# Earlier index refresh and one-hot prefetch on the Vector engine, with the table-rounding prologue interleaved into the first block's lookups

A Trainium2 kernel in raw Bass, reviewed for correctness before it was run.

## The reference

~~~python
import numpy as np
import jax
import jax.numpy as jnp
def _softmax(x, axis=-1):
    return jax.nn.softmax(x, axis=axis)
def _gelu(x):
    return jax.nn.gelu(x, approximate=True)
def _silu(x):
    return jax.nn.silu(x)
def _sigmoid(x):
    return jax.nn.sigmoid(x)
def _layernorm(x, axis=-1, eps=1e-05):
    m = jnp.mean(x, axis=axis, keepdims=True)
    v = jnp.var(x, axis=axis, keepdims=True)
    return (x - m) / jnp.sqrt(v + eps)
def _scatter_add(tgt, idx, src, axis=0):
    return tgt.at[idx].add(src)
def _segment_sum(src, seg, n):
    return jax.ops.segment_sum(src, seg, n)
kernel_name = 'mk_dlrm_tower_d1_rec_r8_3367c5'
def setup_inputs(seed: int=0):
    np.random.seed(seed)
    _w = jnp.asarray
    def _rec_inputs():
        import jax
        import jax.numpy as jnp
        _tk = jax.random.key(seed)
        dense_ctx = jax.random.normal(jax.random.fold_in(_tk, 190), (2048, 16), jnp.float32)
        ids = jnp.stack([jax.random.randint(jax.random.fold_in(_tk, 200 + f), (2048,), 0, v, jnp.int32) for f, v in enumerate([1250, 12500, 12500, 1000, 1000, 1000, 125000, 1000, 1250, 12500, 12500, 1250, 12500, 1000, 1250, 1250, 1250, 12500, 12500, 1000, 1000, 1000, 1250, 12500, 1250, 1250, 1250, 1250, 1250, 1000, 1250, 1250])], axis=1)
        tbl_0 = 0.05 * jax.random.normal(jax.random.fold_in(_tk, 500 + 0), (1250, 128), jnp.float32)
        tbl_1 = 0.05 * jax.random.normal(jax.random.fold_in(_tk, 500 + 1), (12500, 128), jnp.float32)
        tbl_2 = 0.05 * jax.random.normal(jax.random.fold_in(_tk, 500 + 2), (12500, 128), jnp.float32)
        tbl_3 = 0.05 * jax.random.normal(jax.random.fold_in(_tk, 500 + 3), (1000, 128), jnp.float32)
        tbl_4 = 0.05 * jax.random.normal(jax.random.fold_in(_tk, 500 + 4), (1000, 128), jnp.float32)
        tbl_5 = 0.05 * jax.random.normal(jax.random.fold_in(_tk, 500 + 5), (1000, 128), jnp.float32)
        tbl_6 = 0.05 * jax.random.normal(jax.random.fold_in(_tk, 500 + 6), (125000, 128), jnp.float32)
        tbl_7 = 0.05 * jax.random.normal(jax.random.fold_in(_tk, 500 + 7), (1000, 128), jnp.float32)
        tbl_8 = 0.05 * jax.random.normal(jax.random.fold_in(_tk, 500 + 8), (1250, 128), jnp.float32)
        tbl_9 = 0.05 * jax.random.normal(jax.random.fold_in(_tk, 500 + 9), (12500, 128), jnp.float32)
        tbl_10 = 0.05 * jax.random.normal(jax.random.fold_in(_tk, 500 + 10), (12500, 128), jnp.float32)
        tbl_11 = 0.05 * jax.random.normal(jax.random.fold_in(_tk, 500 + 11), (1250, 128), jnp.float32)
        tbl_12 = 0.05 * jax.random.normal(jax.random.fold_in(_tk, 500 + 12), (12500, 128), jnp.float32)
        tbl_13 = 0.05 * jax.random.normal(jax.random.fold_in(_tk, 500 + 13), (1000, 128), jnp.float32)
        tbl_14 = 0.05 * jax.random.normal(jax.random.fold_in(_tk, 500 + 14), (1250, 128), jnp.float32)
        tbl_15 = 0.05 * jax.random.normal(jax.random.fold_in(_tk, 500 + 15), (1250, 128), jnp.float32)
        tbl_16 = 0.05 * jax.random.normal(jax.random.fold_in(_tk, 500 + 16), (1250, 128), jnp.float32)
        tbl_17 = 0.05 * jax.random.normal(jax.random.fold_in(_tk, 500 + 17), (12500, 128), jnp.float32)
        tbl_18 = 0.05 * jax.random.normal(jax.random.fold_in(_tk, 500 + 18), (12500, 128), jnp.float32)
        tbl_19 = 0.05 * jax.random.normal(jax.random.fold_in(_tk, 500 + 19), (1000, 128), jnp.float32)
        tbl_20 = 0.05 * jax.random.normal(jax.random.fold_in(_tk, 500 + 20), (1000, 128), jnp.float32)
        tbl_21 = 0.05 * jax.random.normal(jax.random.fold_in(_tk, 500 + 21), (1000, 128), jnp.float32)
        tbl_22 = 0.05 * jax.random.normal(jax.random.fold_in(_tk, 500 + 22), (1250, 128), jnp.float32)
        tbl_23 = 0.05 * jax.random.normal(jax.random.fold_in(_tk, 500 + 23), (12500, 128), jnp.float32)
        tbl_24 = 0.05 * jax.random.normal(jax.random.fold_in(_tk, 500 + 24), (1250, 128), jnp.float32)
        tbl_25 = 0.05 * jax.random.normal(jax.random.fold_in(_tk, 500 + 25), (1250, 128), jnp.float32)
        tbl_26 = 0.05 * jax.random.normal(jax.random.fold_in(_tk, 500 + 26), (1250, 128), jnp.float32)
        tbl_27 = 0.05 * jax.random.normal(jax.random.fold_in(_tk, 500 + 27), (1250, 128), jnp.float32)
        tbl_28 = 0.05 * jax.random.normal(jax.random.fold_in(_tk, 500 + 28), (1250, 128), jnp.float32)
        tbl_29 = 0.05 * jax.random.normal(jax.random.fold_in(_tk, 500 + 29), (1000, 128), jnp.float32)
        tbl_30 = 0.05 * jax.random.normal(jax.random.fold_in(_tk, 500 + 30), (1250, 128), jnp.float32)
        tbl_31 = 0.05 * jax.random.normal(jax.random.fold_in(_tk, 500 + 31), (1250, 128), jnp.float32)
        _rk = jax.random.fold_in(_tk, 7)
        W_top1 = 0.0441942 * jax.random.normal(jax.random.fold_in(_tk, 801), (512, 512), jnp.float32)
        W_top2 = 0.0441942 * jax.random.normal(jax.random.fold_in(_tk, 802), (512, 256), jnp.float32)
        W_top3 = 0.0625 * jax.random.normal(jax.random.fold_in(_tk, 803), (256, 1), jnp.float32)
        b_top1 = jnp.zeros((512,), jnp.float32)
        b_top2 = jnp.zeros((256,), jnp.float32)
        return (dense_ctx, ids, tbl_0, tbl_1, tbl_2, tbl_3, tbl_4, tbl_5, tbl_6, tbl_7, tbl_8, tbl_9, tbl_10, tbl_11, tbl_12, tbl_13, tbl_14, tbl_15, tbl_16, tbl_17, tbl_18, tbl_19, tbl_20, tbl_21, tbl_22, tbl_23, tbl_24, tbl_25, tbl_26, tbl_27, tbl_28, tbl_29, tbl_30, tbl_31, W_top1, b_top1, W_top2, b_top2, W_top3)
    dense_ctx, ids, tbl_0, tbl_1, tbl_2, tbl_3, tbl_4, tbl_5, tbl_6, tbl_7, tbl_8, tbl_9, tbl_10, tbl_11, tbl_12, tbl_13, tbl_14, tbl_15, tbl_16, tbl_17, tbl_18, tbl_19, tbl_20, tbl_21, tbl_22, tbl_23, tbl_24, tbl_25, tbl_26, tbl_27, tbl_28, tbl_29, tbl_30, tbl_31, W_top1, b_top1, W_top2, b_top2, W_top3 = _rec_inputs()
    def _L0_rec_setup():
        import jax, jax.numpy as jnp
        import numpy as np
        N_FEATS = 32
        EMBED_D = 128
        BATCH = 2048
        SELF_INTERACTION = False
        key = jax.random.key(seed)
        x = jax.random.normal(key, (BATCH, N_FEATS, EMBED_D), dtype=jnp.float32)
        return {'x': x}
    _L0_rec_all = _L0_rec_setup()
    _L0_rec_in = {k: v for k, v in _L0_rec_all.items() if k in ()}
    del _L0_rec_all
    return {'dense_ctx': dense_ctx, 'ids': ids, 'tbl_0': tbl_0, 'tbl_1': tbl_1, 'tbl_2': tbl_2, 'tbl_3': tbl_3, 'tbl_4': tbl_4, 'tbl_5': tbl_5, 'tbl_6': tbl_6, 'tbl_7': tbl_7, 'tbl_8': tbl_8, 'tbl_9': tbl_9, 'tbl_10': tbl_10, 'tbl_11': tbl_11, 'tbl_12': tbl_12, 'tbl_13': tbl_13, 'tbl_14': tbl_14, 'tbl_15': tbl_15, 'tbl_16': tbl_16, 'tbl_17': tbl_17, 'tbl_18': tbl_18, 'tbl_19': tbl_19, 'tbl_20': tbl_20, 'tbl_21': tbl_21, 'tbl_22': tbl_22, 'tbl_23': tbl_23, 'tbl_24': tbl_24, 'tbl_25': tbl_25, 'tbl_26': tbl_26, 'tbl_27': tbl_27, 'tbl_28': tbl_28, 'tbl_29': tbl_29, 'tbl_30': tbl_30, 'tbl_31': tbl_31, 'W_top1': W_top1, 'b_top1': b_top1, 'W_top2': W_top2, 'b_top2': b_top2, 'W_top3': W_top3}
def reference(dense_ctx, ids, tbl_0, tbl_1, tbl_2, tbl_3, tbl_4, tbl_5, tbl_6, tbl_7, tbl_8, tbl_9, tbl_10, tbl_11, tbl_12, tbl_13, tbl_14, tbl_15, tbl_16, tbl_17, tbl_18, tbl_19, tbl_20, tbl_21, tbl_22, tbl_23, tbl_24, tbl_25, tbl_26, tbl_27, tbl_28, tbl_29, tbl_30, tbl_31, W_top1, b_top1, W_top2, b_top2, W_top3):
    import jax
    import jax.numpy as jnp
    def _L0_rec_ref(x):
        import jax, jax.numpy as jnp
        import numpy as np
        N_FEATS = 32
        EMBED_D = 128
        BATCH = 2048
        SELF_INTERACTION = False
        B, N, D = x.shape
        dot = jnp.einsum('bnd,bmd->bnm', x, x)
        k = 0 if SELF_INTERACTION else 1
        iu, ju = jnp.triu_indices(N, k=k)
        flat = dot[:, iu, ju]
        return flat
    e = jnp.stack([tbl_0[ids[:, 0]], tbl_1[ids[:, 1]], tbl_2[ids[:, 2]], tbl_3[ids[:, 3]], tbl_4[ids[:, 4]], tbl_5[ids[:, 5]], tbl_6[ids[:, 6]], tbl_7[ids[:, 7]], tbl_8[ids[:, 8]], tbl_9[ids[:, 9]], tbl_10[ids[:, 10]], tbl_11[ids[:, 11]], tbl_12[ids[:, 12]], tbl_13[ids[:, 13]], tbl_14[ids[:, 14]], tbl_15[ids[:, 15]], tbl_16[ids[:, 16]], tbl_17[ids[:, 17]], tbl_18[ids[:, 18]], tbl_19[ids[:, 19]], tbl_20[ids[:, 20]], tbl_21[ids[:, 21]], tbl_22[ids[:, 22]], tbl_23[ids[:, 23]], tbl_24[ids[:, 24]], tbl_25[ids[:, 25]], tbl_26[ids[:, 26]], tbl_27[ids[:, 27]], tbl_28[ids[:, 28]], tbl_29[ids[:, 29]], tbl_30[ids[:, 30]], tbl_31[ids[:, 31]]], axis=1)
    z = _L0_rec_ref(e)
    z = z.reshape(z.shape[0], -1)
    h = jnp.concatenate([z, dense_ctx], axis=1)
    h = jnp.maximum(h @ W_top1 + b_top1, 0.0)
    h = jnp.maximum(h @ W_top2 + b_top2, 0.0)
    y = h @ W_top3
    return y
_drawn_inputs = setup_inputs
def setup_inputs(seed=0):
    import zlib
    import numpy as np
    out = dict(_drawn_inputs(seed))
    spreads = {'b_top1': (0.0, 0.1), 'b_top2': (0.0, 0.1)}
    factors = {}
    for name, (base, spread) in spreads.items():
        noise = np.random.default_rng([zlib.crc32(name.encode()), seed]).standard_normal(out[name].shape)
        drawn = base * np.exp(spread * noise) if base else spread * noise
        out[name] = jnp.asarray(drawn.astype(out[name].dtype))
    for name, factor in factors.items():
        out[name] = (out[name] * factor).astype(out[name].dtype)
    return out
~~~

## The kernel before

This version passed the check below.

~~~python
from contextlib import ExitStack
import concourse.bass as bass
from concourse import mybir
F32 = mybir.dt.float32
F16 = mybir.dt.float16
F32R = mybir.dt.float32r
I32 = mybir.dt.int32
ALU = mybir.AluOpType
ACT = mybir.ActivationFunctionType
P = 128
BATCH = 2048
FEATS = 32
DENSE = 16
TILES = BATCH // P
BLOCK_TILES = 2
BLOCKS = TILES // BLOCK_TILES
BS = BLOCK_TILES * P
LAST = BLOCKS - 1
FIRST_TILE = slice(0, P)
SECOND_TILE = slice(P, BS)
GROUP = 4
LOOKED = (3, 4, 5, 7, 13, 19, 20, 21, 29, 0)
CHUNKS = (8,) * 9 + (10,)
RP = 125
MAX_CHUNKS = max(CHUNKS)
GATHERED = tuple(f for f in range(FEATS) if f not in LOOKED)
ORDER = GATHERED + LOOKED
NG = len(GATHERED)
NL = len(LOOKED)
RING = 3
RAW = 3
FIRST_TURNS = 4
GROUPS = -(-NG // GROUP)
CHUNK_AT = [sum(CHUNKS[:j]) for j in range(NL + 1)]
SLOT_CHUNKS = [max(CHUNKS[j::RING]) for j in range(RING)]
SLOT_AT = [sum(SLOT_CHUNKS[:j]) for j in range(RING + 1)]
ALIKE = [(j, j + CHUNKS.count(CHUNKS[j])) for j in range(NL) if j == 0 or CHUNKS[j] != CHUNKS[j - 1]]
LOOKED_BANKS = -(-NL // 2)
QUADS = 4
QT = P // QUADS
PLANES = 6
WHOLE = ((0, 32, 26, 6, 0),
         (1, 32, 20, 6, 0),
         (2, 32, 0, 6, 0),
         (3, 32, 6, 2, 0))
ON_TOP = ((0, 1, 1, 1, 5),
          (1, 8, 2, 6, 0),
          (2, 20, 14, 6, 0),
          (3, 14, 8, 6, 0))
DENSE_AT = (3, 16, 2)
H1 = 512
H2 = 256
C1 = H1 // P
C2 = H2 // P
SECOND_TURNS = C1 - (GROUPS - FIRST_TURNS)
assert SECOND_TURNS + 4 == GROUPS
DMA = 16
def group(g):
    return range(g * GROUP, min((g + 1) * GROUP, NG))
def turns_after_lookup(j):
    return [j // 2] if j % 2 == 1 and j // 2 < FIRST_TURNS else []
def turns_after_chunk(c):
    return ((0, FIRST_TURNS + c),) if FIRST_TURNS + c < GROUPS else ((1, FIRST_TURNS + c - GROUPS),)
def build(nc, ids, lookup_ids, lookup_counts, row_counts, first_rows, tables, dense, eye, w1, b1, w2, b2, w3, out):
    with ExitStack() as ctx:
        def sb(name, shape, dt=F32):
            return ctx.enter_context(nc.sbuf_tensor(name, shape, dt))
        def pb(name, shape):
            return ctx.enter_context(nc.psum_tensor(name, shape, F32))
        def sem(name):
            return ctx.enter_context(nc.semaphore(name))
        ids_sb = sb("ids_sb", [P, TILES, FEATS], I32)
        counts_sb = sb("counts_sb", [P, 2, FEATS])
        rows_all = sb("rows_all", [P, TILES, FEATS], I32)
        rows = [sb(f"rows{h}", [P, FEATS], I32) for h in range(2)]
        gathered = sb("gathered", [P, 2, NG, P])
        lookup_counts_sb = sb("lookup_counts_sb", [BLOCKS * NL, 2])
        lookup_row = sb("lookup_row", [BLOCKS * NL, BS], F16)
        lookup_rows = nc.dram_tensor("lookup_rows", (BLOCKS, NL * BS), F16).ap()
        row_sb = sb("row_sb", [P, NL, BS], F16)
        first_rows_sb = sb("first_rows_sb", [P, len(ALIKE)])
        onehot = sb("onehot", [P, SLOT_AT[RING], BS], F32R)
        high = sb("high", [P, CHUNK_AT[NL] * P], F32R)
        low = sb("low", [P, CHUNK_AT[NL] * P], F32R)
        embT = sb("embT", [P, BS, FEATS])
        pairs = sb("pairs", [P, PLANES, BS])
        lookup_sb = pairs[0:BLOCKS * NL, 0, :].bitcast(I32)
        lookup_wrapped = pairs[0:BLOCKS * NL, 1, :]
        wrapped = pairs[:, 2:4, :].rearrange("p r b -> p (r b)").rearrange("p (t f) -> p t f", f=FEATS)
        eye_sb = sb("eye_sb", [P, P])
        w1_place = sb("w1_place", [P, RAW * MAX_CHUNKS * P])
        w1_sb = w1_place[:, 0:PLANES * H1].rearrange("p (r n) -> p r n", r=PLANES)
        raw = w1_place[0:RP].rearrange("p (s n) -> p s n", s=RAW)
        w2_sb = sb("w2_sb", [P, C1, H2])
        w3_sb = sb("w3_sb", [P, C2])
        b1_sb = sb("b1_sb", [P, C1])
        b2_sb = sb("b2_sb", [P, C2])
        h1T = sb("h1T", [P, C1, BS])
        h2T = sb("h2T", [P, C2, BS])
        y_sb = sb("y_sb", [P, TILES])
        dots = pb("dots", [P, QT, FEATS])
        trans = [pb(f"trans{k}", [P, GROUP, P]) for k in range(2)]
        hidden = [pb(f"hidden{k}", [P, H1]) for k in range(2)]
        looked = [pb(f"looked{k}", [P, 2, BS]) for k in range(2)]
        y_ps = hidden[0][:, BS:BS + BLOCK_TILES]
        ids_loaded = sem("ids_loaded")
        lookup_ids_loaded = sem("lookup_ids_loaded")
        index_step = sem("index_step")
        rows_ready = sem("rows_ready")
        lookup_step = sem("lookup_step")
        lookup_stored = sem("lookup_stored")
        row_loaded = sem("row_loaded")
        rows_shifted = sem("rows_shifted")
        first_rows_loaded = sem("first_rows_loaded")
        raw_loaded = [sem(f"raw_loaded{k}") for k in range(RAW)]
        high_done = sem("high_done")
        low_done = sem("low_done")
        onehot_ready = sem("onehot_ready")
        lookups = sem("lookups")
        looked_free = sem("looked_free")
        admitted = sem("admitted")
        eye_loaded = sem("eye_loaded")
        dense_in = sem("dense_in")
        weights_loaded = sem("weights_loaded")
        got = [[sem(f"got{h}_{q}") for q in range(GROUPS)] for h in range(2)]
        turned = sem("turned")
        trans_free = sem("trans_free")
        dotted = sem("dotted")
        whole_dve = sem("whole_dve")
        whole_act = sem("whole_act")
        pairs_dve = sem("pairs_dve")
        pairs_act = sem("pairs_act")
        layer_out = sem("layer_out")
        relu_done = sem("relu_done")
        y_out = sem("y_out")
        y_moved = sem("y_moved")
        stored = sem("stored")
        def move_dots(copy, h, quads, parts):
            for s in quads:
                for c, n, m, cols, r in parts:
                    inst = copy(
                        pairs[32 * c:32 * c + n, r:r + cols, h * P + s * QT:h * P + (s + 1) * QT].rearrange(
                            "p r t -> p t r"),
                        dots[32 * s:32 * s + n, :, m:m + cols])
            return inst
        block = ctx.enter_context(nc.Block())
        @block.sync
        def _(sp):
            sp.dma_start(ids_sb[:], ids.rearrange("(p t) f -> p t f", t=TILES)).then_inc(ids_loaded, DMA)
            sp.dma_start(lookup_sb, lookup_ids).then_inc(lookup_ids_loaded, DMA)
            for j, f in enumerate(LOOKED):
                if j >= RAW:
                    sp.wait_ge(low_done, j - RAW + 1)
                src = tables[f].rearrange("(p c) d -> p (c d)", c=CHUNKS[j])
                for p0, p1 in ((0, RP // 16 * 16), (RP // 16 * 16, RP)):
                    sp.dma_start(raw[p0:p1, j % RAW, 0:CHUNKS[j] * P], src[p0:p1, :]).then_inc(raw_loaded[j % RAW], DMA)
            sp.wait_ge(low_done, NL)
            for dst, src in ((w1_sb, w1), (w2_sb[:], w2), (w3_sb[:], w3), (b1_sb[:], b1), (b2_sb[:], b2)):
                sp.dma_start(dst, src).then_inc(weights_loaded, DMA)
            def load_dense(k):
                sp.wait_ge(dotted, 2 * k + 1)
                c, n, r = DENSE_AT
                sp.dma_start(pairs[32 * c + n:32 * c + n + DENSE, r:r + 1, :], dense[bass.ds(k, 1), :, :].rearrange(
                    "o f b -> f o b")).then_inc(dense_in, DMA)
            with sp.Fori(0, LAST) as k:
                sp.wait_ge(onehot_ready, NL * (k + 1))
                sp.dma_start(row_sb[:], lookup_rows[bass.ds(k + 1, 1), :].broadcast_to([P, NL * BS]).rearrange(
                    "p (j b) -> p j b", j=NL)).then_inc(row_loaded, DMA)
                load_dense(k)
            load_dense(LAST)
            sp.wait_ge(y_moved, BLOCKS + 1)
            sp.dma_start(out.rearrange("(p t) o -> p (t o)", t=TILES), y_sb[:]).then_inc(stored, DMA)
            sp.wait_ge(stored, DMA)
        @block.gpsimd
        def _(pool):
            def one_block(k, first):
                for h in range(BLOCK_TILES):
                    pool.wait_ge(rows_ready, 2 * k + (h + 1))
                    pool.sem_inc(admitted)
                    for q in range(GROUPS):
                        if not first:
                            pool.wait_ge(turned, 2 * GROUPS * (k - 1) + (GROUPS * h + q + 1))
                            pool.sem_inc(admitted)
                        for g in group(q):
                            f = GATHERED[g]
                            nc.gpsimd.indirect_dma_start(
                                out=gathered[:, h, g, :], out_offset=None, in_=tables[f],
                                in_offset=bass.IndirectOffsetOnAxis(ap=rows[h][:, f:f + 1], axis=0),
                            ).then_inc(got[h][q], DMA)
            one_block(0, True)
            with pool.Fori(1, BLOCKS) as k:
                one_block(k, False)
        @block.vector
        def _(dve):
            dve.sem_inc(y_moved)
            step = 0
            def tile_rows(step, t0, t1):
                nrows, last = (counts_sb[:, n:n + 1, :].broadcast_to([P, t1 - t0, FEATS]) for n in range(2))
                nc.vector.scalar_tensor_tensor(wrapped[:, t0:t1], ids_sb[:, t0:t1], 0.0, nrows, ALU.is_lt,
                                               ALU.mult).then_inc(index_step, 1)
                dve.wait_ge(index_step, step + 1)
                nc.vector.tensor_tensor(wrapped[:, t0:t1], wrapped[:, t0:t1], ids_sb[:, t0:t1],
                                        ALU.add).then_inc(index_step, 1)
                dve.wait_ge(index_step, step + 2)
                nc.vector.scalar_tensor_tensor(rows_all[:, t0:t1], wrapped[:, t0:t1], 0.0, last, ALU.max,
                                               ALU.min).then_inc(index_step, 1)
                dve.wait_ge(index_step, step + 3)
            dve.wait_ge(ids_loaded, 2 * DMA)
            tile_rows(0, 0, 2)
            for h in range(2):
                nc.vector.tensor_copy(rows[h][:], rows_all[:, h, :]).then_inc(rows_ready, 1)
            dve.wait_ge(lookup_ids_loaded, 2 * DMA)
            nc.vector.tensor_scalar(lookup_wrapped, lookup_sb, 0.0, lookup_counts_sb[:, 0:1], ALU.is_lt,
                                    ALU.mult).then_inc(lookup_step, 1)
            dve.wait_ge(lookup_step, 1)
            nc.vector.tensor_tensor(lookup_wrapped, lookup_wrapped, lookup_sb, ALU.add).then_inc(lookup_step, 1)
            dve.wait_ge(lookup_step, 2)
            nc.vector.tensor_scalar(lookup_row[:], lookup_wrapped, 0.0, lookup_counts_sb[:, 1:2], ALU.max,
                                    ALU.min).then_inc(lookup_step, 1)
            tile_rows(3, 2, TILES)
            dve.wait_ge(lookup_step, 3)
            nc.vector.memset(pairs[96:P, 2:PLANES, :], 0.0).then_inc(pairs_dve, 1)
            def split_low(j):
                dve.wait_ge(high_done, j + 1)
                part = slice(CHUNK_AT[j] * P, CHUNK_AT[j + 1] * P)
                nc.vector.tensor_tensor(low[0:RP, part], raw[:, j % RAW, 0:CHUNKS[j] * P],
                                        high[0:RP, part].bitcast(F32), ALU.subtract).then_inc(low_done, 1)
            def make_onehot(j):
                for c in range(CHUNKS[j]):
                    inst = nc.vector.tensor_scalar(onehot[0:RP, SLOT_AT[j % RING] + c, :], row_sb[0:RP, j, :],
                                                   float(c), None, ALU.is_equal)
                inst.then_inc(onehot_ready, 1)
            def next_rows(k, h):
                dve.wait_ge(turned, 2 * GROUPS * k + GROUPS * (h + 1))
                nc.vector.tensor_copy(rows[h][:], rows_all[:, bass.ds(2 * k + (2 + h), 1), :].rearrange(
                    "p o f -> p (o f)")).then_inc(rows_ready, 1)
            def other_onehots(k):
                for j in range(RING, NL):
                    dve.wait_ge(lookups, NL * k + (j - RING + 1))
                    make_onehot(j)
            def first_onehots(k, after_lookups=True):
                dve.wait_ge(row_loaded, DMA * (k + 1))
                for n, (j0, j1) in enumerate(ALIKE):
                    inst = nc.vector.tensor_scalar(row_sb[:, j0:j1, :], row_sb[:, j0:j1, :],
                                                   first_rows_sb[:, n:n + 1], None, ALU.subtract)
                inst.then_inc(rows_shifted, 1)
                dve.wait_ge(rows_shifted, k + 1)
                if after_lookups:
                    dve.wait_ge(lookups, NL * k)
                for j in range(RING):
                    make_onehot(j)
            def move_dots_of(k, h):
                dve.wait_ge(dotted, 2 * k + (h + 1))
                move_dots(nc.vector.tensor_copy, h, (0, 1), WHOLE).then_inc(whole_dve, 1)
                dve.wait_ge(whole_dve, 2 * k + (h + 1))
                move_dots(nc.vector.tensor_copy, h, (0, 1), ON_TOP).then_inc(pairs_dve, 1)
            def move_results(k):
                dve.wait_ge(y_out, k + 1)
                nc.vector.tensor_copy(y_sb[:, bass.ds(2 * k, 2)], y_ps).then_inc(y_moved, 1)
            for j in range(RING):
                split_low(j)
            dve.wait_ge(first_rows_loaded, DMA)
            first_onehots(0, False)
            for j in range(RING, NL):
                split_low(j)
                dve.wait_ge(lookups, j - RING + 1)
                make_onehot(j)
            next_rows(0, 0)
            first_onehots(1)
            move_dots_of(0, 0)
            next_rows(0, 1)
            move_dots_of(0, 1)
            with dve.Fori(1, LAST) as k:
                other_onehots(k)
                next_rows(k, 0)
                first_onehots(k + 1)
                move_dots_of(k, 0)
                next_rows(k, 1)
                move_results(k - 1)
                move_dots_of(k, 1)
            other_onehots(LAST)
            move_dots_of(LAST, 0)
            move_results(LAST - 1)
            move_dots_of(LAST, 1)
            move_results(LAST)
        @block.scalar
        def _(act):
            act.dma_start(counts_sb[:], row_counts).then_inc(ids_loaded, DMA)
            act.dma_start(lookup_counts_sb[:], lookup_counts).then_inc(lookup_ids_loaded, DMA)
            act.dma_start(first_rows_sb[:], first_rows).then_inc(first_rows_loaded, DMA)
            act.dma_start(eye_sb[:], eye).then_inc(eye_loaded, DMA)
            act.sem_inc(pairs_act)
            act.sem_inc(trans_free, 2)
            act.sem_inc(looked_free, 2)
            for j in range(NL):
                if j == 1:
                    act.wait_ge(lookup_step, 3)
                    act.dma_start(lookup_rows.rearrange("k (j b) -> (k j) b", j=NL),
                                  lookup_row[:]).then_inc(lookup_stored, DMA)
                act.wait_ge(raw_loaded[j % RAW], 2 * DMA * (j // RAW + 1))
                nc.scalar.copy(high[0:RP, CHUNK_AT[j] * P:CHUNK_AT[j + 1] * P],
                               raw[:, j % RAW, 0:CHUNKS[j] * P]).then_inc(high_done, 1)
                if j == 2:
                    act.wait_ge(lookup_stored, DMA)
                    act.dma_start(row_sb[:], lookup_rows[0:1, :].broadcast_to([P, NL * BS]).rearrange(
                        "p (j b) -> p j b", j=NL)).then_inc(row_loaded, DMA)
            def move_turned(k, h, g):
                act.wait_ge(turned, 2 * GROUPS * k + (GROUPS * h + g + 1))
                places = group(g)
                nc.scalar.copy(
                    embT[:, h * P:(h + 1) * P, places[0]:places[-1] + 1].rearrange("p b f -> p f b"),
                    trans[g % 2][:, 0:len(places), :]).then_inc(trans_free, 1)
            def lookups_and_turns(k):
                for j in range(NL):
                    if j % 2 == 1 or j == NL - 1:
                        first = j // 2 * 2
                        act.wait_ge(lookups, NL * k + (j + 1))
                        nc.scalar.copy(embT[:, :, NG + first:NG + j + 1].rearrange("p b f -> p f b"),
                                       looked[j // 2 % 2][:, 0:j + 1 - first, :]).then_inc(looked_free, 1)
                    for g in turns_after_lookup(j):
                        move_turned(k, 0, g)
            def relu(rnd, u, cols=slice(0, BS)):
                c, (dst, bias) = (u, (h1T, b1_sb)) if u < C1 else (u - C1, (h2T, b2_sb))
                act.wait_ge(layer_out, (C1 + C2) * rnd + (u + 1))
                nc.scalar.activation(dst[:, c, cols], hidden[u % 2][:, cols], ACT.Relu,
                                     bias=bias[:, c:c + 1]).then_inc(relu_done, 1)
            def move_dots_of(k, h):
                act.wait_ge(dotted, 2 * k + (h + 1))
                move_dots(nc.scalar.copy, h, (2, 3), WHOLE).then_inc(whole_act, 1)
                act.wait_ge(whole_act, 2 * k + (h + 1))
                move_dots(nc.scalar.copy, h, (2, 3), ON_TOP).then_inc(pairs_act, 1)
            def layers_and_turns(k):
                for c in range(C1):
                    relu(k - 1, c)
                    for h, g in turns_after_chunk(c):
                        move_turned(k, h, g)
                move_dots_of(k, 0)
                move_turned(k, 1, SECOND_TURNS)
                relu(k - 1, C1)
                move_turned(k, 1, SECOND_TURNS + 1)
                relu(k - 1, C1 + 1)
                move_turned(k, 1, SECOND_TURNS + 2)
            lookups_and_turns(0)
            for g in range(FIRST_TURNS, GROUPS):
                move_turned(0, 0, g)
            move_dots_of(0, 0)
            for g in range(GROUPS):
                move_turned(0, 1, g)
            move_dots_of(0, 1)
            act.wait_ge(weights_loaded, 5 * DMA)
            with act.Fori(1, LAST) as k:
                lookups_and_turns(k)
                layers_and_turns(k)
                move_turned(k, 1, GROUPS - 1)
                move_dots_of(k, 1)
            lookups_and_turns(LAST)
            layers_and_turns(LAST)
            for c in range(C1):
                relu(LAST, c, FIRST_TILE)
                if c == C1 - 2:
                    move_turned(LAST, 1, GROUPS - 1)
            move_dots_of(LAST, 1)
            for c in range(C2):
                relu(LAST, C1 + c, FIRST_TILE)
            for u in range(C1 + C2):
                relu(BLOCKS, u, SECOND_TILE)
        @block.tensor
        def _(pe):
            pe.wait_ge(eye_loaded, DMA)
            def look_up(k, j):
                bank, half = j // 2 % 2, j % 2
                if half == 0:
                    pe.wait_ge(looked_free, LOOKED_BANKS * k + (j // 2 + 1 + (LOOKED_BANKS % 2 if j == 0 else 0)))
                pe.wait_ge(onehot_ready, NL * k + (j + 1))
                for c in range(CHUNKS[j]):
                    at = (CHUNK_AT[j] + c) * P
                    for part in (high, low):
                        inst = nc.tensor.matmul(looked[bank][:, half, :], part[0:RP, at:at + P],
                                                onehot[0:RP, SLOT_AT[j % RING] + c, :],
                                                start=(c == 0 and part is high),
                                                stop=(c == CHUNKS[j] - 1 and part is low))
                inst.then_inc(lookups, 1)
            def turn(k, h, g):
                pe.wait_ge(got[h][g], len(group(g)) * DMA * (k + 1))
                pe.wait_ge(trans_free, 2 * GROUPS * k + (GROUPS * h + g + 1))
                for j, place in enumerate(group(g)):
                    inst = nc.tensor.transpose(trans[g % 2][:, j, :], gathered[:, h, place, :], eye_sb[:])
                inst.then_inc(turned, 1)
            def dot(k, h):
                pe.wait_ge(looked_free, LOOKED_BANKS * k + (LOOKED_BANKS + 2))
                pe.wait_ge(trans_free, 2 * GROUPS * k + (GROUPS * (h + 1) + 2))
                pe.wait_ge(pairs_dve, 2 * k + (h + 1))
                pe.wait_ge(pairs_act, 2 * k + (h + 1))
                for t in range(QT):
                    for s in range(QUADS):
                        e = embT[:, h * P + s * QT + t, :]
                        inst = nc.tensor.matmul(dots[32 * s:32 * s + 32, t, :], e, e, start=True, stop=True)
                inst.then_inc(dotted, 1)
            def layer1(rnd, c, cols=slice(0, BS)):
                if c >= 2:
                    pe.wait_ge(relu_done, (C1 + C2) * rnd + (c - 1))
                for r in range(PLANES):
                    inst = nc.tensor.matmul(hidden[c % 2][:, cols], w1_sb[:, r, c * P:(c + 1) * P],
                                            pairs[:, r, cols], start=(r == 0), stop=(r == PLANES - 1))
                inst.then_inc(layer_out, 1)
            def layer2(rnd, c, cols=slice(0, BS)):
                pe.wait_ge(relu_done, (C1 + C2) * rnd + C1)
                for r in range(C1):
                    inst = nc.tensor.matmul(hidden[c % 2][:, cols], w2_sb[:, r, c * P:(c + 1) * P],
                                            h1T[:, r, cols], start=(r == 0), stop=(r == C1 - 1))
                inst.then_inc(layer_out, 1)
            def layer3(rnd):
                pe.wait_ge(relu_done, (C1 + C2) * (rnd + 1))
                for h in range(BLOCK_TILES):
                    for r in range(C2):
                        inst = nc.tensor.matmul(y_ps[:, h:h + 1], h2T[:, r, h * P:(h + 1) * P], w3_sb[:, r:r + 1],
                                                start=(r == 0), stop=(r == C2 - 1))
                inst.then_inc(y_out, 1)
            def wait_pairs(tiles, blocks):
                pe.wait_ge(pairs_dve, tiles + 1)
                pe.wait_ge(pairs_act, tiles + 1)
                pe.wait_ge(dense_in, DMA * blocks)
            for j in range(NL):
                pe.wait_ge(low_done, j + 1)
                look_up(0, j)
                for g in turns_after_lookup(j):
                    turn(0, 0, g)
            for g in range(FIRST_TURNS, GROUPS):
                turn(0, 0, g)
            dot(0, 0)
            for g in range(GROUPS):
                turn(0, 1, g)
            dot(0, 1)
            look_up(1, 0)
            pe.wait_ge(weights_loaded, 5 * DMA)
            def block_before(k):
                for j in range(1, NL):
                    look_up(k, j)
                    for g in turns_after_lookup(j):
                        turn(k, 0, g)
                wait_pairs(2 * k, k)
                pe.wait_ge(y_moved, k)
                for c in range(C1):
                    layer1(k - 1, c)
                    for h, g in turns_after_chunk(c):
                        turn(k, h, g)
                dot(k, 0)
                turn(k, 1, SECOND_TURNS)
                layer2(k - 1, 0)
                turn(k, 1, SECOND_TURNS + 1)
                layer2(k - 1, 1)
                turn(k, 1, SECOND_TURNS + 2)
            with pe.Fori(1, LAST) as k:
                block_before(k)
                turn(k, 1, GROUPS - 1)
                look_up(k + 1, 0)
                layer3(k - 1)
                dot(k, 1)
            block_before(LAST)
            layer3(LAST - 1)
            wait_pairs(TILES - 1, BLOCKS)
            pe.wait_ge(y_moved, BLOCKS)
            for c in range(C1):
                layer1(LAST, c, FIRST_TILE)
                if c == C1 - 2:
                    turn(LAST, 1, GROUPS - 1)
            dot(LAST, 1)
            for c in range(C2):
                layer2(LAST, c, FIRST_TILE)
            wait_pairs(TILES, BLOCKS)
            pe.wait_ge(relu_done, (C1 + C2) * BLOCKS)
            for c in range(C1):
                layer1(BLOCKS, c, SECOND_TILE)
            for c in range(C2):
                layer2(BLOCKS, c, SECOND_TILE)
            layer3(BLOCKS)
def pair_rows():
    import numpy as np
    lies = {}
    for c, n, m, cols, r in WHOLE + ON_TOP:
        for row in range(n):
            for col in range(cols):
                lies[32 * c + row, r + col] = (row, m + col)
    where = {f: n for n, f in enumerate(ORDER)}
    first = {}
    for at, pair in lies.items():
        first.setdefault(frozenset(pair), at)
    place = np.full((P, PLANES), -1)
    at = 0
    for a in range(FEATS):
        for b in range(a + 1, FEATS):
            place[first[frozenset((where[a], where[b]))]] = at
            at += 1
    c, n, r = DENSE_AT
    place[32 * c + n:32 * c + n + DENSE, r] = at + np.arange(DENSE)
    return place
def kernel(**inputs):
    import concourse.bacc as bacc
    import numpy as np
    from concourse.bass_utils import run_bass_kernel_spmd
    tables = [np.ascontiguousarray(inputs[f"tbl_{f}"]) for f in range(FEATS)]
    w_top1 = np.asarray(inputs["W_top1"])
    counts = np.array([t.shape[0] for t in tables], np.float32)
    arrays = {
        "ids": np.ascontiguousarray(inputs["ids"]),
        "lookup_ids": np.ascontiguousarray(
            np.asarray(inputs["ids"])[:, LOOKED].reshape(P, BLOCKS, BLOCK_TILES, NL).transpose(1, 3, 2, 0)
        ).reshape(BLOCKS * NL, BS),
        "lookup_counts": np.tile(np.stack([counts, counts - 1], 1)[list(LOOKED)], (BLOCKS, 1)),
        "first_rows": np.arange(P, dtype=np.float32)[:, None] * np.array([CHUNKS[j] for j, _ in ALIKE], np.float32),
        "row_counts": np.ascontiguousarray(np.broadcast_to(np.stack([counts, counts - 1]), (P, 2, FEATS))),
        "dense": np.ascontiguousarray(
            np.asarray(inputs["dense_ctx"]).reshape(P, BLOCKS, BLOCK_TILES, DENSE).transpose(1, 3, 2, 0)
        ).reshape(BLOCKS, DENSE, BS),
        "eye": np.eye(P, dtype=np.float32),
        "w1": np.ascontiguousarray(np.pad(w_top1, ((0, 1), (0, 0)))[pair_rows()]),
        "b1": np.ascontiguousarray(np.asarray(inputs["b_top1"]).reshape(C1, P).T),
        "w2": np.ascontiguousarray(np.asarray(inputs["W_top2"]).reshape(C1, P, H2).transpose(1, 0, 2)),
        "b2": np.ascontiguousarray(np.asarray(inputs["b_top2"]).reshape(C2, P).T),
        "w3": np.ascontiguousarray(np.asarray(inputs["W_top3"]).reshape(C2, P).T),
    }
    for f, table in enumerate(tables):
        arrays[f"tbl_{f}"] = table
    nc = bacc.Bacc("TRN2", target_bir_lowering=False, num_devices=1)
    ap = {n: nc.dram_tensor(n, a.shape, mybir.dt.from_np(a.dtype), kind="ExternalInput").ap()
          for n, a in arrays.items()}
    out = nc.dram_tensor("y", (BATCH, 1), F32, kind="ExternalOutput").ap()
    build(nc, ap["ids"], ap["lookup_ids"], ap["lookup_counts"], ap["row_counts"], ap["first_rows"],
          [ap[f"tbl_{f}"] for f in range(FEATS)], ap["dense"], ap["eye"],
          ap["w1"], ap["b1"], ap["w2"], ap["b2"], ap["w3"], out)
    return run_bass_kernel_spmd(nc, [arrays], core_ids=[0]).results[0]["y"]
~~~

## The change

The change shortens waits between engines in a software-pipelined DLRM tower. The copies that refresh the row indices of the next block now wait for the gathers that read them to land, instead of waiting for the transposes. The fourth one-hot of each block is built ahead, once that block's first lookup has freed its slot, so the Tensor engine finds four one-hots ready. On the Scalar engine only four table roundings stay in the prologue, and the other six run between the evacuations of block 0's lookups.

~~~diff
--- before.py
+++ after.py
@@ -230,13 +230,14 @@
                     inst = nc.vector.tensor_scalar(onehot[0:RP, SLOT_AT[j % RING] + c, :], row_sb[0:RP, j, :],
                                                    float(c), None, ALU.is_equal)
                 inst.then_inc(onehot_ready, 1)
             def next_rows(k, h):
-                dve.wait_ge(turned, 2 * GROUPS * k + GROUPS * (h + 1))
+                for q in range(GROUPS):
+                    dve.wait_ge(got[h][q], len(group(q)) * DMA * (k + 1))
                 nc.vector.tensor_copy(rows[h][:], rows_all[:, bass.ds(2 * k + (2 + h), 1), :].rearrange(
                     "p o f -> p (o f)")).then_inc(rows_ready, 1)
             def other_onehots(k):
-                for j in range(RING, NL):
+                for j in range(RING + 1, NL):
                     dve.wait_ge(lookups, NL * k + (j - RING + 1))
                     make_onehot(j)
             def first_onehots(k, after_lookups=True):
                 dve.wait_ge(row_loaded, DMA * (k + 1))
@@ -248,8 +249,11 @@
                 if after_lookups:
                     dve.wait_ge(lookups, NL * k)
                 for j in range(RING):
                     make_onehot(j)
+            def next_onehot(k):
+                dve.wait_ge(lookups, NL * k + 1)
+                make_onehot(RING)
             def move_dots_of(k, h):
                 dve.wait_ge(dotted, 2 * k + (h + 1))
                 move_dots(nc.vector.tensor_copy, h, (0, 1), WHOLE).then_inc(whole_dve, 1)
                 dve.wait_ge(whole_dve, 2 * k + (h + 1))
@@ -267,18 +271,20 @@
                 make_onehot(j)
             next_rows(0, 0)
             first_onehots(1)
             move_dots_of(0, 0)
+            move_dots_of(0, 1)
             next_rows(0, 1)
-            move_dots_of(0, 1)
+            next_onehot(1)
             with dve.Fori(1, LAST) as k:
                 other_onehots(k)
                 next_rows(k, 0)
                 first_onehots(k + 1)
                 move_dots_of(k, 0)
+                move_results(k - 1)
+                next_onehot(k + 1)
+                move_dots_of(k, 1)
                 next_rows(k, 1)
-                move_results(k - 1)
-                move_dots_of(k, 1)
             other_onehots(LAST)
             move_dots_of(LAST, 0)
             move_results(LAST - 1)
             move_dots_of(LAST, 1)
@@ -291,28 +297,31 @@
             act.dma_start(eye_sb[:], eye).then_inc(eye_loaded, DMA)
             act.sem_inc(pairs_act)
             act.sem_inc(trans_free, 2)
             act.sem_inc(looked_free, 2)
-            for j in range(NL):
-                if j == 1:
-                    act.wait_ge(lookup_step, 3)
-                    act.dma_start(lookup_rows.rearrange("k (j b) -> (k j) b", j=NL),
-                                  lookup_row[:]).then_inc(lookup_stored, DMA)
+            def round_high(j):
                 act.wait_ge(raw_loaded[j % RAW], 2 * DMA * (j // RAW + 1))
                 nc.scalar.copy(high[0:RP, CHUNK_AT[j] * P:CHUNK_AT[j + 1] * P],
                                raw[:, j % RAW, 0:CHUNKS[j] * P]).then_inc(high_done, 1)
-                if j == 2:
-                    act.wait_ge(lookup_stored, DMA)
-                    act.dma_start(row_sb[:], lookup_rows[0:1, :].broadcast_to([P, NL * BS]).rearrange(
-                        "p (j b) -> p j b", j=NL)).then_inc(row_loaded, DMA)
+            round_high(0)
+            act.wait_ge(lookup_step, 3)
+            act.dma_start(lookup_rows.rearrange("k (j b) -> (k j) b", j=NL), lookup_row[:]).then_inc(lookup_stored, DMA)
+            round_high(1)
+            round_high(2)
+            act.wait_ge(lookup_stored, DMA)
+            act.dma_start(row_sb[:], lookup_rows[0:1, :].broadcast_to([P, NL * BS]).rearrange(
+                "p (j b) -> p j b", j=NL)).then_inc(row_loaded, DMA)
+            round_high(3)
             def move_turned(k, h, g):
                 act.wait_ge(turned, 2 * GROUPS * k + (GROUPS * h + g + 1))
                 places = group(g)
                 nc.scalar.copy(
                     embT[:, h * P:(h + 1) * P, places[0]:places[-1] + 1].rearrange("p b f -> p f b"),
                     trans[g % 2][:, 0:len(places), :]).then_inc(trans_free, 1)
-            def lookups_and_turns(k):
+            def lookups_and_turns(k, with_highs=False):
                 for j in range(NL):
+                    if with_highs and j + RING + 1 < NL:
+                        round_high(j + RING + 1)
                     if j % 2 == 1 or j == NL - 1:
                         first = j // 2 * 2
                         act.wait_ge(lookups, NL * k + (j + 1))
                         nc.scalar.copy(embT[:, :, NG + first:NG + j + 1].rearrange("p b f -> p f b"),
@@ -339,9 +348,9 @@
                 relu(k - 1, C1)
                 move_turned(k, 1, SECOND_TURNS + 1)
                 relu(k - 1, C1 + 1)
                 move_turned(k, 1, SECOND_TURNS + 2)
-            lookups_and_turns(0)
+            lookups_and_turns(0, True)
             for g in range(FIRST_TURNS, GROUPS):
                 move_turned(0, 0, g)
             move_dots_of(0, 0)
             for g in range(GROUPS):
~~~

## The check

The check is the build for the chip, then a run in the instruction-level simulator with its race detector on. The run must end, and the outputs must be finite and agree with the reference within bounds. The ways it can end:

A. it passes
B. a data race: two accesses to the same memory (SBUF, PSUM or DRAM) that nothing orders, a PSUM bank conflict among them
C. a semaphore race: a wait that different increments can meet, or an increment or clear that is not ordered with a wait and can change what the wait sees
D. deadlock or hang: instructions wait on each other for ever, whether the build finds the cycle, the simulator stops, or the run times out
E. NaN or inf turns up in an output or on the way
F. wrong values: finite, but they differ from the reference by more than the check allows
G. a read of memory that was never written or still holds another tile's data, or an access out of bounds
H. the build refuses the kernel: no space, an operand or instruction that the hardware rules do not allow, or a check of the builder such as low-precision accumulation
I. the chip stops the program with an error

## The review, before the run

The constants that matter are NL=10, RING=3, RAW=3, GROUPS=6 (five groups of 4, one of 2), BLOCKS=8, LAST=7.

**`rows[h]` reuse.** This is the riskiest edit, because the `turned` wait is gone. The gathers of block k read `rows[h]` and increment `got[h][q]` by 16 each. `next_rows` now waits `len(group(q)) * DMA * (k + 1)` for all six q, which is 64(k+1) or 32(k+1). That is the full count for blocks 0..k, so no partial set of DMAs can meet it. Gathers of block k+1 need `rows_ready` of 2(k+1)+h+1, which the copy after that wait raises. No later increment can therefore overtake the DVE wait. PE's own wait on `got` is protected by the Pool's `turned` wait.

**`gathered` reuse.** An early `rows_ready` no longer implies finished transposes. Pool still waits `turned, 2 * GROUPS * (k - 1) + (GROUPS * h + q + 1)` before each group, so overwriting stays ordered.

**One-hot slots.** j=3 shares slot 0 with j=0 of its block and j=9 of the block before. `next_onehot(k)` waits `lookups, NL * k + 1`, after both. `other_onehots` now covers j=4..9 with waits NL·k+2..NL·k+7. `onehot_ready` still rises in j order, 3+1+6=10 per block. `next_onehot` runs for 1 before the loop and 2..7 inside it, so block 7 is complete and no nonexistent block 8 is awaited.

**`row_sb`.** `next_onehot(k+1)` follows `first_onehots(k+1)`, which waits for `row_loaded` and `rows_shifted`. SP reloads only at `onehot_ready` 10(k+1), after all ten readers of block k.

**Deadlock in the steady loop.**
- DVE waits for `look_up(k+1,0)` in `next_onehot(k+1)`. PE runs it before `layer3(k-1)` and needs `first_onehots(k+1)`, which is earlier on DVE. `move_results(k-1)` already waits beyond that point.
- `next_rows(k,1)` now follows `move_dots_of(k,1)`. Only block k+1's second-tile gathers need it, and PE uses those after `dot(k,1)`.
- `block_before(k)` needs `y_moved` ≥ k. The initial increment plus `move_results(0..k-2)` supply it.
- Before the loop, `move_dots_of(0,1)` uses `rows[1]` gathers issued from the initial copy, so it does not need `next_rows(0,1)`. `next_onehot(1)` waits for `look_up(1,0)`, which follows `dot(0,1)`.

**Deadlock in the prologue.** This place deserves the least trust.
- `round_high` runs for 0..3, then for 4..9 at j=0..5, each once and in order.
- `round_high(6)` at j=2 needs raw slot 0's third load, which SP issues at `low_done` 4. `split_low(3)` needs `high_done` 4, already given.
- `round_high(7)` needs `low_done` 5. That follows `lookups` 1 and `high_done` 5.
- `round_high(8)` needs `low_done` 6. That follows `lookups` 2 and `high_done` 6, given at j=1.
- `round_high(9)` needs `low_done` 7. That follows `lookups` 3 and `high_done` 7, given at j=2.
- ACT's waits for `lookups` 2, 4, 6 need roundings up to j=2, 3, 5, all earlier in ACT's stream. PE's `looked_free` 3 for j=4 comes from ACT's j=1 copy.
- The row load for block 0 still follows `round_high(2)`, so `first_onehots(0, False)` is served.

**`raw`, `high`, `w1_place`.** SP rewrites a raw slot after `low_done` j−2, which implies the high copy too. PE waits `low_done, j + 1` in block 0. The weights land after `low_done` 10. Safe.

**PSUM.** `y_ps` shares `hidden[0]`. `layer3` follows every relu of its round, and `layer1` waits `y_moved`, so moving `move_results` earlier creates no overlap. `dots` is still guarded by `pairs_dve` and `pairs_act`, with DVE and ACT on different quadrants.

**`pairs`.** Scratch aliases finish before the `pairs_dve` memset increment. Dense loads still follow `dotted` 2k+1. Safe.

**Numerics, shapes, dtypes.** The operands of every compute instruction are unchanged; only order and waits move.

A 0.94, B 0.015, C 0.015, D 0.015, E 0.002, F 0.005, G 0.003, H 0.004, I 0.001.

Forecast: A

## The result

The version passed the check.

## An earlier try

An earlier version of this change read memory that it had not written, or went out of bounds:

~~~text
RuntimeError: Attempt to read data for sbuf tensor high (id: 17) accessed memory that's uninitialized
~~~

From that version to this one:

~~~diff
--- before.py
+++ after.py
@@ -236,7 +236,7 @@
                 nc.vector.tensor_copy(rows[h][:], rows_all[:, bass.ds(2 * k + (2 + h), 1), :].rearrange(
                     "p o f -> p (o f)")).then_inc(rows_ready, 1)
             def other_onehots(k):
-                for j in range(RING, NL):
+                for j in range(RING + 1, NL):
                     dve.wait_ge(lookups, NL * k + (j - RING + 1))
                     make_onehot(j)
             def first_onehots(k, after_lookups=True):
@@ -250,6 +250,9 @@
                     dve.wait_ge(lookups, NL * k)
                 for j in range(RING):
                     make_onehot(j)
+            def next_onehot(k):
+                dve.wait_ge(lookups, NL * k + 1)
+                make_onehot(RING)
             def move_dots_of(k, h):
                 dve.wait_ge(dotted, 2 * k + (h + 1))
                 move_dots(nc.vector.tensor_copy, h, (0, 1), WHOLE).then_inc(whole_dve, 1)
@@ -271,12 +274,14 @@
             move_dots_of(0, 0)
             move_dots_of(0, 1)
             next_rows(0, 1)
+            next_onehot(1)
             with dve.Fori(1, LAST) as k:
                 other_onehots(k)
                 next_rows(k, 0)
                 first_onehots(k + 1)
                 move_dots_of(k, 0)
                 move_results(k - 1)
+                next_onehot(k + 1)
                 move_dots_of(k, 1)
                 next_rows(k, 1)
             other_onehots(LAST)
@@ -312,9 +317,9 @@
                 nc.scalar.copy(
                     embT[:, h * P:(h + 1) * P, places[0]:places[-1] + 1].rearrange("p b f -> p f b"),
                     trans[g % 2][:, 0:len(places), :]).then_inc(trans_free, 1)
-            def lookups_and_turns(k, first=False):
+            def lookups_and_turns(k, with_highs=False):
                 for j in range(NL):
-                    if first and j + RING + 1 < NL:
+                    if with_highs and j + RING + 1 < NL:
                         round_high(j + RING + 1)
                     if j % 2 == 1 or j == NL - 1:
                         first = j // 2 * 2
~~~

## Which parts matter

Each of these was run through the same check:

- the change without its part at lines 234 to 234 (from `dve.wait_ge(turned, 2 * GROUPS * k + GROUPS * (h + 1))`) of the kernel before: passed the check
- the change without its part at lines 303 to 306 (from `if j == 2:`) of the kernel before: deadlocked ("DeadlockException: Deadlock detected! / simulate(): machine quiescent with 20 timeline(s) still parked — deadlock: /   core 0 I-1001: parked on SemWait { wait: SyncWait { sync_type: semaphore, id: 110, ant_name: Some("raw_loaded1"), wait_mode: sem_ge_imm, wait_value: Some(64), wait_reg: None }, receive_overhead_ns: 8 }")

## Why

The shipped version passed. The places below are ordered by risk.

**Rounding in block 0.** Four calls stay ahead: `round_high(0)` to `round_high(3)`. Then `if with_highs and j + RING + 1 < NL:` issues `round_high(j + RING + 1)`, which is 4 to 9 at j=0 to 5. `high_done` therefore reaches n only after the first n tables are rounded (tables are numbered here by their place in `LOOKED`), and `dve.wait_ge(high_done, j + 1)` in `split_low` relies on exactly that.

The earlier try named its flag `first`, and the same loop assigns `first = j // 2 * 2`.
- At j=0 and j=1 the flag is True, so tables 4 and 5 are rounded. Then `first` becomes 0.
- At j=2 and j=3 the flag is 0, so tables 6 and 7 are skipped. At j=3 `first` becomes 2.
- At j=4 the flag is truthy again, and `round_high(8)` raises `high_done` to 7.

`split_low(6)` waits for 7, so it proceeds and reads the part of `high` for table 6, which nothing wrote. That matches the message about `sbuf tensor high`. The same step between versions also added `next_onehot`, but that function does not touch `high`.

**The lead of four.** With the part at lines 303 to 306 left out, the four leading calls, the store to `lookup_rows` and the separate first load of `row_sb` are gone. The old `if j == 2:` body then falls inside `round_high`.
- ACT's first call is `round_high(4)`, which waits for `raw_loaded[1]` at 2·16·2 = 64.
- SP is to issue that load at j=4, but it stands earlier, at j=3, on `low_done` 1.
- DVE stands at `split_low(0)`, on `high_done` 1, which only ACT raises, after its wait.

So ACT waits for SP, SP for DVE, and DVE for ACT. The message shows `raw_loaded1` at 64. In the shipped version `round_high(4)` needs `low_done` 2, which tables 0 and 1 already supply.

**Index rows.** `next_rows` waits on `got[h][q]` for `len(group(q)) * DMA * (k + 1)`: 64(k+1) for five groups and 32(k+1) for the last. These are full counts, and gathers of block k+1 cannot add to them, because they need `rows_ready` 2k+3+h, raised by the copy after the wait. The run that kept the old `turned` wait also passed, so this edit is not needed for correctness. Overwriting `gathered` stays guarded by the Pool's own `turned` wait.

**One-hot slots.** One-hot 3 shares slot 0 with one-hot 0, and `dve.wait_ge(lookups, NL * k + 1)` puts the write after the lookup of table 0. The count per block stays 3+1+6=10. The call before the loop serves block 1, and six trips serve blocks 2 to 7.

Leaving `other_onehots` at `range(RING, NL)` would add an eleventh increment per block. Placing `next_onehot(k + 1)` before `first_onehots(k + 1)` would make DVE wait for a lookup whose one-hot stands later in its own stream. Neither slip was run.

**Order at the loop's end.** On PE, `look_up(k + 1, 0)` stands before `layer3(k - 1)`. DVE's `move_results(k - 1)` waits for that layer, so the wait in `next_onehot(k + 1)` is already met when DVE reaches it.

The runs do not settle the one-hot part by itself, since the one run of the change shown without it, the earlier try, also carried the name clash, nor whether any part saves time.

## On a chip

The runs shown say nothing of speed, nor of how the chip's fp32r rounding in the copy to `high` compares with the simulator's. The new wait on `got` asks for full counts, in line with the Trainium skill's page "DMA: Bandwidth & Descriptors", which says that only the full increment means the data has landed; no chip run is shown.

## The review in hindsight

The forecast of A was right. The review gave its least trust to the prologue, and both failing variants shown fail there.

The deciding step was the enumeration "`round_high` runs for 0..3, then for 4..9 at j=0..5, each once and in order". It rests on the flag staying true through the loop. The review does not say that the flag is a separate name from the loop's local `first`, which is the one thing that set the earlier try apart here. Its list is nevertheless correct for the code it read.

The following steps, from `round_high(6)` with `low_done` 4 to `round_high(9)` with `low_done` 7, work through the ACT, SP and DVE ring with real numbers, though they do not list `round_high(3)` to `round_high(5)`, which need `low_done` 1 to 3. That is the ring that locked, at `round_high(4)`, when the leading calls were left out.

For `next_rows` the review argued from full counts and from `rows_ready`. The run that kept the old wait passed too, which shows that "the riskiest edit" is optional, not how fragile it is.

## What to carry to other kernels

When work is moved from a simple loop into another loop behind a flag, list which indices are really issued on every trip, and check that nothing in the body assigns the flag's name. A counting semaphore says how many steps finished, not which: a skipped step can let a later one meet its count, and the reader may then get memory that was never written. When a prologue is split, write out the ring of load, rounding and consumption with counts, because leaving out its first steps can deadlock it, as it did here.
